# Two-layer graph attention with layer normalisation over a dense adjacency matrix

A Trainium2 kernel in raw Bass, and a series of changes to it. Each change is traced through the code, then its result is given.

The fast path runs two graph attention layers over 4096 nodes, with TensorE, VectorE, ScalarE and the sync engine each following its own program and ordered only by counting semaphores. In the prologue VectorE normalises blocks of four row tiles, TensorE transposes and projects them, and ScalarE and VectorE split the scaled values into high and low `parts`. Adjacency halves are packed into `byte_tiles`, combined by `words`, transposed by `turn` and stored in `bits` by `keep`. In 128 steps `compare`, `cut_neg` and `cut_pos` fill a ring of 12 mask pairs, which TensorE multiplies with `parts` into three accumulators in PSUM. VectorE evacuates finished tiles, and `judge` forms a verdict from the recorded bounds.

## The inputs

The reference program's inputs, by name, type and shape:

~~~text
x: float32 [4096, 128]
adj: int32 [4096, 4096]
L0_gnn_W: float32 [128, 128]
L0_gnn_a: float32 [256, 1]
L1_gnn_W: float32 [128, 128]
L1_gnn_a: float32 [256, 1]
~~~

## The kernel

This version passes the check below. Parts that the changes do not touch are left out, as marked.

~~~python
from contextlib import ExitStack
import concourse.bass as bass
from concourse import mybir
P = 128
ALPHA = 0.2
MASKED = 9.0e15
EPS = 1e-5
BYTES = 4
BITS = (0x08, 0x10, 0x20, 0x40)
BIT_VALUE = (2.0 ** -6, 2.0 ** -5, 2.0 ** -3, 2.0)
ALL_BITS = 0x78787878
N = 4096
TILES = N // P
ROWS = 4
BLOCK = ROWS * P
BLOCKS = N // BLOCK
GROUPS = N // (BYTES * P)
RING = 12
HALF = N // 2
HALVES = 2 * TILES
ADJ_RING = 4
COLS = 2 * (P + 1)
ACC_RING = 3
LOW_SCALE = 2048.0
T_MAX = 6.0
S_MAX = 50.0
V_BOUND = 10.0
DEN_UNIT = 16.0
FILL = 2.0 ** -60
TINY = 1e-30
HUGE = 1e30
ALU = mybir.AluOpType
ACT = mybir.ActivationFunctionType
AX = mybir.AxisListType
# ... lines 35 to 40 left out
U8 = mybir.dt.uint8
I8 = mybir.dt.int8
def word(bit):
    return bit * 0x01010101
def at_positions(pairs):
    table = {}
    for what, position in pairs:
        table.setdefault(position, []).append(what)
    return table
STEPS = 2 * BLOCKS * GROUPS
ORDER = list(range(71)) + [72, 73, 74, 71] + list(range(75, STEPS))
RANK = {q: i for i, q in enumerate(ORDER)}
EARLY_AT = {6: (0, 1), 7: (2, 3)}
EARLY_STEPS = 4
def dve_bytes(q):
    return (0,) if q >= 44 else ()
def act_bytes(q):
    return tuple(byte for byte in range(BYTES) if byte not in dve_bytes(q))
SIGNED = [sum(len(act_bytes(q)) for q in ORDER[:i + 1]) for i in range(STEPS)]
BELOW = [sum(len(dve_bytes(q)) for q in ORDER[:i + 1]) for i in range(STEPS)]
EARLY_TILES = 8
PACKS_DVE = {m for m in range(2 * EARLY_TILES, HALVES) if m % 2 == 0 or m % 16 == 3}
def packs_until(m):
    by_dve = sum(h in PACKS_DVE for h in range(m + 1))
    return m + 1 - by_dve, by_dve
WORDS = {n: 7 + (7 * (n - EARLY_TILES)) // 5 for n in range(EARLY_TILES, TILES)}
WORDS_AT = at_positions(WORDS.items())
KEEP_AT = at_positions((n, i + 2) for n, i in WORDS.items())
TURN_AT = at_positions((n, i - 3) for n, i in WORDS.items())
PACK_AT = at_positions((m, WORDS[m // 2] - 1) for m in range(2 * EARLY_TILES, HALVES))
EVAC = {b: (9, 10, 12, 14) for b in range(2 * BLOCKS)} | {BLOCKS - 1: (9, 10, 12, 13), BLOCKS: (12, 13, 14, 16)}
ELU = {b: (12, 16) for b in range(2 * BLOCKS)} | {BLOCKS - 1: (12, 14), BLOCKS: (15, 18)}
UPDATE = {b: (13, 17) for b in range(2 * BLOCKS)} | {BLOCKS - 1: (13, 14), BLOCKS: (16, 19)}
EVAC_AT = at_positions((ROWS * b + k, GROUPS * b + EVAC[b][k]) for b in range(2 * BLOCKS) for k in range(ROWS))
ELU_AT = at_positions((2 * b + p, GROUPS * b + ELU[b][p]) for b in range(2 * BLOCKS) for p in range(2))
UPDATE_AT = at_positions((2 * b + p, GROUPS * b + UPDATE[b][p]) for b in range(2 * BLOCKS) for p in range(2))
NORM2 = [42, 45, 48, 51, 54, 59, 65, 70]
MOMENTS2_AT = at_positions((c, i - (2 if c < 6 else 0)) for c, i in enumerate(NORM2))
ROOT2_AT = at_positions((c, i - (1 if c < 6 else 0)) for c, i in enumerate(NORM2))
NORM2_AT = at_positions(enumerate(NORM2))
TURN2_AT = at_positions((c, i - 3) for c, i in enumerate(NORM2) if c < 6)
RELU2_AT = at_positions((c, i + (2 if c < 6 else 1)) for c, i in enumerate(NORM2))
ROW2_AT = at_positions((c, i - 2) for c, i in enumerate(NORM2) if c < 6)
VALUE2_AT = at_positions((c, i - 1) for c, i in enumerate(NORM2) if c < 6)
KEEP_ROW2_AT = at_positions((c, i + (3 if c < 6 else 2)) for c, i in enumerate(NORM2))
BOUND2_AT = at_positions((c, i + (4 if c < 6 else 2)) for c, i in enumerate(NORM2))
EXP2_AT = at_positions((c, i + (5 if c < 6 else 2)) for c, i in enumerate(NORM2))
SCALE2_AT = at_positions((c, i + (5 if c < 6 else 3)) for c, i in enumerate(NORM2))
HIGH2_AT = at_positions((c, i + (6 if c < 6 else 3)) for c, i in enumerate(NORM2))
LOW2_AT = at_positions((c, i + (7 if c < 6 else 4)) for c, i in enumerate(NORM2))
FINISH2 = 75
def fast_path(nc, x_in, adj, weights, out, mem):
    with ExitStack() as ctx:
        def sem(name):
            return ctx.enter_context(nc.semaphore(name))
        def sems(name, count=2):
            return [sem(f"{name}{k}") for k in range(count)]
        x_sb, s_rows, bits, psum = mem["x_sb"], mem["s_rows"], mem["bits"], mem["psum"]
# ... lines 99 to 103 left out
        scratch = [mem["scratch0"], mem["scratch1"]]
        x_in_sem = sems("x_loaded", BLOCKS)
        w_loaded = sems("w_loaded")
        prep = sems("prep")
        n2_psum = sems("n2_psum")
        ln = sems("ln")
        root_ready = sems("root_ready")
        refined = sems("refined")
        norm_ready = sems("norm_ready")
        h_psum = sems("h_psum")
        hT_ready = sems("hT_ready")
        s_psum = sems("s_psum")
        s_kept = sems("s_kept")
        projected = sems("projected")
        bounded = sems("bounded")
        kept = sems("kept")
        exp_t = sems("exp_t")
        gained = sems("gained")
        v_scaled = sems("v_scaled")
        hi_ready = sems("hi_ready")
        parts_ready = sems("parts_ready")
        fin = sems("fin")
        mean_psum = sems("mean_psum")
        row_exp = sems("row_exp")
        weights_ready = sems("weights_ready")
        fill_ready = sems("fill_ready")
        adj_in = sems("adj_in", ADJ_RING)
        packed_act, packed_dve = sem("packed_act"), sem("packed_dve")
        words_ready = sem("words_ready")
# ... lines 133 to 139 left out
        acc_done = sem("acc_done")
        acc_read = sem("acc_read")
        ep = sem("ep")
        h_ready = sem("h_ready")
        e_neg = sem("e_neg")
        e_ready = sem("e_ready")
        up_ready = sem("up_ready")
        x_done = sem("x_done")
        stored = sem("stored")
        judging = sem("judging")
        counted = sem("counted")
        logged = sems("logged")
        weight_root_steps = sems("weight_root_steps")
        word_steps = sem("word_steps")
        LN_STEPS = 3
        def acc(t, sign):
            return psum[:, 2 * (t % ACC_RING) + sign, :]
        v_psum = psum[:, 6:8, 0:2 * (P + 2)].rearrange("p a (b f) -> p a b f", b=2)
        h_bank = [psum[:, 5, :], psum[:, 6, :]]
        norm_bank = [psum[:, 5, 0:P], psum[:, 4, 0:P]]
        s_bank = [psum[:, 5, :], psum[:, 7, :]]
        def tr(n):
            bank = 4 if n < EARLY_TILES else 6 + n % 2
            return psum[:, bank, 0:2 * P].rearrange("p (w i) -> p w i", w=2)
        def wait_packed(eng, m):
            by_act, by_dve = packs_until(m)
            if m in PACKS_DVE:
                eng.wait_ge(packed_dve, by_dve)
            else:
                eng.wait_ge(packed_act, by_act)
        def sync(sp):
            x_rows = x_in.rearrange("(c p k) f -> c p k f", p=P, k=ROWS)
            def load_x(c):
                sp.dma_start(x_sb[:, c * ROWS:(c + 1) * ROWS, :], x_rows[c, :, :, :]).then_inc(x_in_sem[c], 16)
# ... lines 174 to 193 left out
            for b in range(BLOCKS):
                for k in range(0, ROWS, 2):
                    if b < BLOCKS - 1 and k == 0:
                        continue
                    first = 0 if b < BLOCKS - 1 else k
                    sp.wait_ge(x_done, 2 * BLOCKS + 2 * b + k // 2 + 1)
                    sp.dma_start(out_rows[b, :, first:k + 2, :], x_sb[:, b * ROWS + first:b * ROWS + k + 2, :])\
# ... lines 201 to 203 left out
        def tensor_program(pe):
            def weight_norm(layer):
                pe.wait_ge(prep[layer], 1)
                nc.tensor.matmul(norm_bank[layer], ones[:, :], low[layer]["squares"], start=True, stop=True)\
                    .then_inc(n2_psum[layer], 1)
            def turn_h(layer, c):
                pe.wait_ge(norm_ready[layer], c + 1)
                if layer == 0 and c:
                    pe.wait_ge(s_kept[0], c)
                if layer == 0 and c == 0:
                    pe.wait_ge(prep[0], 4)
                if layer and c:
                    pe.wait_ge(v_scaled[1], 2 * c)
                if layer and c == 0:
                    pe.wait_ge(bits_ready, TILES)
                norm = scratch[layer]["norm"][c % len(scratch[layer]["norm"])]
                for k in range(ROWS):
                    last = nc.tensor.transpose(h_bank[layer][:, k * P:(k + 1) * P], norm[:, k * P:(k + 1) * P],
                                               ident[:, :])
                last.then_inc(h_psum[layer], 1)
# ... lines 224 to 240 left out
            def mean_value(layer):
                pe.wait_ge(fin[layer], 2)
                if layer == 0:
                    pe.wait_ge(s_kept[0], BLOCKS)
                else:
                    pe.wait_ge(v_scaled[1], 2 * BLOCKS)
                nc.tensor.matmul(h_bank[layer][:, 0:P], low[layer]["h_rep"], low[layer]["wx"][:, 0:P],
                                 start=True, stop=True).then_inc(mean_psum[layer], 1)
            def turn(n):
                pe.wait_ge(words_ready, n + 1)
                if n == 0:
                    pe.wait_ge(prep[1], 4)
                elif n < EARLY_TILES:
                    pe.wait_ge(bits_ready, n)
                else:
                    pe.wait_ge(v_scaled[0], 2 * BLOCKS)
                    pe.wait_ge(bits_ready, n - 1)
                for h in range(2):
                    last = nc.tensor.transpose(tr(n)[:, h, :], cw[n % 2][:, h, :].bitcast(F32), ident[:, :])
                last.then_inc(turned, 1)
            def multiply(t, some_groups):
                layer, b, k = t // TILES, t // ROWS, t % ROWS
                if 0 in some_groups:
                    if t == 2:
                        pe.wait_ge(fill_ready[0], 1)
                        pe.wait_ge(bits_ready, EARLY_TILES)
                    if t >= ACC_RING:
                        pe.wait_ge(acc_read, t - ACC_RING + 1)
                for g in some_groups:
                    q = b * GROUPS + g
                    if k == 0:
                        pe.wait_ge(masks_ready, RANK[q] + 1)
                        if b % BLOCKS == 0:
                            pe.wait_ge(parts_ready[layer], 2 * g + 2)
                    for byte in range(BYTES):
                        j = BYTES * g + byte
                        for sign in range(2):
                            mask = (pos_masks, neg_masks)[sign][q % RING][:, k * P:(k + 1) * P].bitcast(FP8)\
                                .rearrange("p (i b) -> p b i", b=BYTES)[:, byte, :]
                            last = nc.tensor.matmul(acc(t, sign)[:, 0:COLS], mask, parts[layer][:, j, sign, :],
                                                    start=(j == 0), stop=(j == TILES - 1 and sign == 1))
                    if k == ROWS - 1:
                        last.then_inc(consumed, 1)
                if GROUPS - 1 in some_groups:
                    if t % TILES == 0:
                        pe.wait_ge(fill_ready[layer], 1)
                    nc.tensor.matmul(acc(t, 0)[:, 0:P + 1], ones16[:, :], low[layer]["fill"], start=False, stop=True)\
                        .then_inc(acc_done, 1)
            def between(phase):
                for n in TURN_AT.get(phase, ()):
                    turn(n)
                for c in VALUE2_AT.get(phase, ()):
                    value(1, c)
                for c in ROW2_AT.get(phase, ()):
                    row(1, c)
                for c in TURN2_AT.get(phase, ()):
                    turn_h(1, c)
            first_half, second_half = range(GROUPS // 2), range(GROUPS // 2, GROUPS)
            def phases(b):
                for p, (pair, half) in enumerate(((0, first_half), (0, second_half), (2, first_half),
                                                  (2, second_half))):
                    for k in range(2):
                        between(b * GROUPS + 2 * p + k)
                        multiply(b * ROWS + pair + k, half)
            weight_norm(0)
            turn_h(0, 0)
            for c in range(BLOCKS):
                row(0, c)
                value(0, c)
                if c < BLOCKS - 1:
                    turn_h(0, c + 1)
                if c == 0:
                    weight_norm(1)
                elif c >= 2:
                    turn(c - 2)
            multiply(0, range(0, 1))
            multiply(1, range(0, 1))
            turn(EARLY_TILES - 2)
            multiply(0, range(1, 2))
            multiply(1, range(1, 2))
            mean_value(0)
            turn(EARLY_TILES - 1)
            for g in range(2, GROUPS):
                multiply(0, range(g, g + 1))
                multiply(1, range(g, g + 1))
            for phase in range(4, 8):
                between(phase)
                multiply(2 + (phase - 4) // 2, (first_half, second_half)[phase % 2])
            for b in range(1, BLOCKS - 1):
                phases(b)
            last_block = (BLOCKS - 1) * GROUPS
            for phase, (k, half) in enumerate(((0, first_half), (1, first_half), (0, second_half), (1, second_half),
                                               (2, first_half), (3, first_half), (2, second_half), (3, second_half))):
                between(last_block + phase)
                multiply(TILES - ROWS + k, half)
                if phase == 4:
                    turn_h(1, 6)
                elif phase == 5:
                    row(1, 6)
                elif phase == 6:
                    value(1, 6)
            multiply(TILES, range(0, 4))
            multiply(TILES + 1, range(0, 4))
            multiply(TILES, range(4, 6))
            turn_h(1, 7)
            multiply(TILES, range(6, 7))
            multiply(TILES + 1, range(4, 5))
            row(1, 7)
            multiply(TILES + 1, range(5, 7))
            value(1, 7)
            multiply(TILES + 2, range(0, 7))
            mean_value(1)
            for k in range(3):
                multiply(TILES + k, range(7, 8))
            multiply(TILES + 3, range(0, 8))
            for b in range(BLOCKS + 1, 2 * BLOCKS):
                phases(b)
                if b == BLOCKS + 1:
                    pe.wait_ge(judging, 2)
                    nc.tensor.matmul(psum[0:1, 6, 0:1], mem["verdict"][:, 1:2], ones[:, 0:1], start=True, stop=True)\
                        .then_inc(counted, 1)
        def scalar_program(act):
            def weight_root(layer):
                act.wait_ge(prep[layer], 5)
                nc.scalar.activation(low[layer]["n2"], low[layer]["n2"], ACT.Ln).then_inc(weight_root_steps[layer], 1)
                act.wait_ge(weight_root_steps[layer], 1)
                nc.scalar.activation(low[layer]["c_v"], low[layer]["n2"], ACT.Exp, scale=-0.5)\
                    .then_inc(weight_root_steps[layer], 1)
            def root(layer, batch, first, count):
                of = slice(first * ROWS, (first + count) * ROWS)
                rstd = low[layer]["rstd"][:, of]
                act.wait_ge(ln[layer], batch * LN_STEPS + 3)
                nc.scalar.activation(rstd, low[layer]["a_"][:, of], ACT.Ln).then_inc(logged[layer], 1)
                act.wait_ge(logged[layer], batch + 1)
                nc.scalar.activation(rstd, rstd, ACT.Exp, scale=-0.5).then_inc(root_ready[layer], 1)
            def relu(layer, c):
                act.wait_ge(h_psum[layer], c + 1)
                hTs = scratch[layer]["hT"]
                if c >= len(hTs):
                    act.wait_ge(projected[layer], c - len(hTs) + 1)
                nc.scalar.activation(hTs[c % len(hTs)], h_bank[layer], ACT.Relu,
                                     accum_out=low[layer]["h_sum"][:, c:c + 1]).then_inc(hT_ready[layer], 1)
            def keep_row(layer, c):
                act.wait_ge(s_psum[layer], c + 1)
                nc.scalar.activation(s_rows[:, c * BLOCK:(c + 1) * BLOCK], s_bank[layer], ACT.Copy)\
                    .then_inc(s_kept[layer], 1)
            def exponents(layer, c):
                act.wait_ge(bounded[layer], c + 1)
                if c >= 2:
                    act.wait_ge(v_scaled[layer], 2 * c - 2)
                e = low[layer]["exps"][c % 2]
                t_low = low[layer]["t_low"][:, c * BYTES:(c + 1) * BYTES]
                nc.scalar.activation(e[:, 0, :], t_low, ACT.Exp)
                nc.scalar.activation(e[:, 1, :], t_low, ACT.Exp, scale=ALPHA).then_inc(exp_t[layer], 1)
            def high(layer, c):
                if layer and c == 0:
                    act.wait_ge(words_ready, TILES)
                scaled = scratch[layer]["scaled"][c % len(scratch[layer]["scaled"])]
                for k in range(2):
                    act.wait_ge(v_scaled[layer], 2 * c + k + 1)
                    nc.scalar.activation(parts[layer][:, c * BYTES:(c + 1) * BYTES, k, 0:P + 1], scaled[:, k, :, :],
                                         ACT.Copy, scale=1.0 / LOW_SCALE).then_inc(hi_ready[layer], 1)
            def row_weights(layer):
                act.wait_ge(fin[layer], 4)
                w4, s_low = low[layer]["w4"], low[layer]["s_low"]
                nc.scalar.activation(w4[:, :, 0], s_low[:, 0, :], ACT.Exp, scale=1.0 - ALPHA)
                nc.scalar.activation(w4[:, :, 2], s_low[:, 1, :], ACT.Exp, scale=ALPHA - 1.0).then_inc(row_exp[layer], 1)
            def pack(m):
                tile, h = m // 2, m % 2
                if tile >= 2:
                    act.wait_ge(words_ready, tile - 1)
                act.wait_ge(adj_in[m % ADJ_RING], 16 * (m // ADJ_RING) + 16)
                nc.scalar.activation(byte_tiles[tile % 2][:, h * (HALF // 4):(h + 1) * (HALF // 4)].bitcast(U8),
                                     adj_sb[m % ADJ_RING], ACT.Relu, bias=127.0, scale=-127.0).then_inc(packed_act, 1)
            def compare(q):
                layer, b, g = q // (BLOCKS * GROUPS), (q // GROUPS) % BLOCKS, q % GROUPS
                if q >= RING:
                    act.wait_ge(consumed, q - RING + 1)
                act.wait_ge(kept[layer], g + 1)
                act.wait_ge(s_kept[layer], b + 1)
                below_t = neg_masks[q % RING].bitcast(I8).rearrange("p (i b) -> p b i", b=BYTES)
                for byte in act_bytes(q):
                    nc.scalar.activation(below_t[:, byte, :], s_rows[:, b * BLOCK:(b + 1) * BLOCK], ACT.Sign,
                                         bias=low[layer]["ts"][:, BYTES * g + byte, 0:1]).then_inc(signed, 1)
            def elu(p):
                of = slice(2 * (p % 2), 2 * (p % 2) + 2)
                act.wait_ge(h_ready, 2 * p + 2)
                if p >= 2:
                    act.wait_ge(x_done, p - 1)
                nc.scalar.activation(e_buf[:, of, :], h_buf[:, of, :], ACT.Relu, scale=-1.0).then_inc(e_neg, 1)
                act.wait_ge(e_neg, p + 1)
                nc.scalar.activation(e_buf[:, of, :], e_buf[:, of, :], ACT.Exp, scale=-1.0).then_inc(e_ready, 1)
            nc.scalar.preload_act_table_set("natural_log_exp_and_others")
            root(0, 0, 0, 1)
            weight_root(0)
            root(0, 1, 1, 1)
            relu(0, 0)
            pack(0)
            for c in range(BLOCKS):
                keep_row(0, c)
                exponents(0, c)
                if c == 1:
                    weight_root(1)
                if c == 0:
                    root(0, 2, 2, 2)
                elif c == 2:
                    root(0, 3, 4, 4)
                if c < BLOCKS - 1:
                    relu(0, c + 1)
                pack(2 * c + 1)
                high(0, c)
                if c < BLOCKS - 1:
                    pack(2 * c + 2)
                for i in EARLY_AT.get(c, ()):
                    compare(ORDER[i])
            row_weights(0)
            for i in range(EARLY_STEPS, STEPS):
                for m in PACK_AT.get(i, ()):
                    if m not in PACKS_DVE:
                        pack(m)
                for p in ELU_AT.get(i, ()):
                    elu(p)
                for c in ROOT2_AT.get(i, ()):
                    root(1, c, c, 1)
                for c in HIGH2_AT.get(i, ()):
                    high(1, c)
                for c in KEEP_ROW2_AT.get(i, ()):
                    keep_row(1, c)
                for c in EXP2_AT.get(i, ()):
                    exponents(1, c)
                for c in RELU2_AT.get(i, ()):
                    relu(1, c)
                if i == FINISH2:
                    row_weights(1)
                compare(ORDER[i])
            for i in range(STEPS, STEPS + 2 * GROUPS + 2):
                for p in ELU_AT.get(i, ()):
                    elu(p)
        def vector_program(dve):
            def square_weights(layer):
                w = low[layer]["w"]
                dve.wait_ge(w_loaded[layer], 32)
                nc.vector.tensor_tensor(low[layer]["squares"], w, w, ALU.mult).then_inc(prep[layer], 1)
            def logit_weights(layer):
                nc.vector.tensor_tensor(low[layer]["products"].rearrange("p (c f) -> p c f", c=2),
                                        low[layer]["a"].rearrange("p (c f) -> p c f", c=2),
                                        low[layer]["w"].unsqueeze(1).broadcast_to([P, 2, P]), ALU.mult)\
                    .then_inc(prep[layer], 1)
                dve.wait_ge(prep[layer], 2)
                nc.vector.reduce_sum(low[layer]["wa"], low[layer]["products"].rearrange("p (c f) -> p c f", c=2),
                                     AX.X).then_inc(prep[layer], 1)
            def largest_norm(layer):
                n2 = low[layer]["n2"]
                dve.wait_ge(n2_psum[layer], 1)
                nc.vector.reduce_max(n2, norm_bank[layer], AX.X).then_inc(prep[layer], 1)
                dve.wait_ge(prep[layer], 4)
                nc.vector.tensor_scalar(mem["bad"][:, 2 * layer:2 * layer + 1], n2, HUGE, None, ALU.is_le)
                nc.vector.tensor_scalar(n2, n2, TINY, None, ALU.max).then_inc(prep[layer], 1)
            def value_weights(layer):
                c_v, k_v, wa, wx = (low[layer][name] for name in ("c_v", "k_v", "wa", "wx"))
                nc.vector.tensor_copy(wx[:, P:P + 1], wa[:, 1:2])
                nc.vector.tensor_copy(wx[:, P + 1:P + 2], wa[:, 0:1])
                nc.vector.tensor_copy(low[layer]["wa1_rep"], wa[:, 0:1].broadcast_to([P, P])).then_inc(prep[layer], 1)
                dve.wait_ge(weight_root_steps[layer], 2)
                nc.vector.tensor_scalar(wx[:, 0:P], low[layer]["w"], c_v, V_BOUND, ALU.mult, ALU.mult)\
                    .then_inc(prep[layer], 1)
                nc.vector.reciprocal(k_v, c_v).then_inc(prep[layer], 1)
                dve.wait_ge(prep[layer], 8)
                nc.vector.tensor_scalar(k_v, k_v, DEN_UNIT / V_BOUND, None, ALU.mult).then_inc(prep[layer], 1)
            def moments(layer, batch, first, count):
                of = slice(first * ROWS, (first + count) * ROWS)
                stats, mv = low[layer]["stats"], low[layer]["mv"]
                for t in range(of.start, of.stop):
                    if layer == 0 and t % ROWS == 0:
                        dve.wait_ge(x_in_sem[t // ROWS], 16)
                    if layer and t % ROWS == 0:
                        dve.wait_ge(x_done, 2 * (t // ROWS) + 2)
                    last = nc.vector.bn_stats(stats[:, t % len_stats, :], x_sb[:, t, :])
                last.then_inc(ln[layer], 1)
                dve.wait_ge(ln[layer], batch * LN_STEPS + 1)
                for t in range(of.start, of.stop):
                    last = nc.vector.bn_aggr(mv[:, t, :], stats[:, t % len_stats, :])
                last.then_inc(ln[layer], 1)
                dve.wait_ge(ln[layer], batch * LN_STEPS + 2)
                nc.vector.tensor_scalar(low[layer]["a_"][:, of], mv[:, of, 1], EPS, None, ALU.add)\
                    .then_inc(ln[layer], 1)
            def refine(layer, batch, first, count):
                of = slice(first * ROWS, (first + count) * ROWS)
                a, q, rstd = low[layer]["a_"][:, of], low[layer]["q"][:, of], low[layer]["rstd"][:, of]
                dve.wait_ge(root_ready[layer], batch + 1)
                nc.vector.scalar_tensor_tensor(q, rstd, -0.5, rstd, ALU.mult, ALU.mult).then_inc(refined[layer], 1)
                dve.wait_ge(refined[layer], batch * LN_STEPS + 1)
                nc.vector.tensor_tensor(q, q, a, ALU.mult).then_inc(refined[layer], 1)
                dve.wait_ge(refined[layer], batch * LN_STEPS + 2)
                nc.vector.scalar_tensor_tensor(rstd, q, 1.5, rstd, ALU.add, ALU.mult).then_inc(refined[layer], 1)
            len_stats = 16
            def normalise(layer, c, batches):
                norms = scratch[layer]["norm"]
                dve.wait_ge(refined[layer], batches * LN_STEPS)
                if c >= len(norms):
                    dve.wait_ge(h_psum[layer], c - len(norms) + 1)
                if layer and c == 0:
                    dve.wait_ge(turned, TILES)
                for k in range(ROWS):
                    t = c * ROWS + k
                    last = nc.vector.tensor_scalar(norms[c % len(norms)][:, k * P:(k + 1) * P], x_sb[:, t, :],
                                                   low[layer]["mv"][:, t, 0:1], low[layer]["rstd"][:, t:t + 1],
                                                   ALU.subtract, ALU.mult)
                last.then_inc(norm_ready[layer], 1)
            def bound(layer, c):
                of = slice(c * BYTES, (c + 1) * BYTES)
                ts_of = v_psum[:, :, :, P:P + 2]
                t_of = v_psum[:, :, :, P]
                dve.wait_ge(projected[layer], c + 1)
                nc.vector.tensor_scalar(low[layer]["t_low"][:, of].rearrange("p (a b) -> p a b", a=2), t_of,
                                        T_MAX, -T_MAX, ALU.min, ALU.max).then_inc(bounded[layer], 1)
                nc.vector.tensor_scalar(low[layer]["neg_t"][:, of].rearrange("p (a b) -> p a b", a=2), t_of, -1.0, None,
                                        ALU.mult)
                nc.vector.tensor_copy(low[layer]["ts"][:, of, :].rearrange("p (a b) s -> p a b s", a=2), ts_of)\
                    .then_inc(kept[layer], 1)
# ... lines 561 to 575 left out
            def lower(layer, c):
                scaled = scratch[layer]["scaled"][c % len(scratch[layer]["scaled"])]
                j = slice(c * BYTES, (c + 1) * BYTES)
                for k in range(2):
                    dve.wait_ge(hi_ready[layer], 2 * c + k + 1)
                    nc.vector.scalar_tensor_tensor(parts[layer][:, j, k, P + 1:COLS], parts[layer][:, j, k, 0:P + 1],
                                                   -LOW_SCALE, scaled[:, k, :, :], ALU.mult, ALU.add)\
                        .then_inc(parts_ready[layer], 1)
# ... lines 584 to 616 left out
            def row_factors(layer):
# ... lines 618 to 624 left out
                nc.vector.tensor_scalar(w4k, w4, of["k_v"], None, ALU.mult).then_inc(weights_ready[layer], 1)
            def pack(m):
                tile, h = m // 2, m % 2
                if tile >= 2:
                    dve.wait_ge(words_ready, tile - 1)
                dve.wait_ge(adj_in[m % ADJ_RING], 16 * (m // ADJ_RING) + 16)
                nc.vector.tensor_scalar(byte_tiles[tile % 2][:, h * (HALF // 4):(h + 1) * (HALF // 4)].bitcast(U8),
                                        adj_sb[m % ADJ_RING], 0, 120.0, ALU.is_le, ALU.mult).then_inc(packed_dve, 1)
            def words(n):
                came = byte_tiles[n % 2].rearrange("p (h s i) -> p h s i", h=2, s=4).bitcast(U32)
                for m in (2 * n, 2 * n + 1):
                    wait_packed(dve, m)
                if n >= 2:
                    dve.wait_ge(turned, n - 1)
                nc.vector.tensor_scalar(cw[n % 2], came[:, :, 0, :], word(BITS[0]), None, ALU.bitwise_and)\
                    .then_inc(word_steps, 1)
                for s in range(1, 4):
                    dve.wait_ge(word_steps, 3 * n + s)
                    nc.vector.scalar_tensor_tensor(cw[n % 2], came[:, :, s, :], word(BITS[s]), cw[n % 2],
                                                   ALU.bitwise_and, ALU.bitwise_or)\
                        .then_inc(word_steps if s < 3 else words_ready, 1)
            def keep(n):
                dve.wait_ge(turned, n + 1)
                nc.vector.tensor_scalar(bits[:, :, n * P:(n + 1) * P], tr(n).bitcast(U32), ALL_BITS, None,
                                        ALU.bitwise_xor).then_inc(bits_ready, 1)
            def compare(i):
                q = ORDER[i]
                layer, b, g = q // (BLOCKS * GROUPS), (q // GROUPS) % BLOCKS, q % GROUPS
                if dve_bytes(q):
                    if q >= RING:
                        dve.wait_ge(consumed, q - RING + 1)
                    dve.wait_ge(kept[layer], g + 1)
                    dve.wait_ge(s_kept[layer], b + 1)
                below_t = neg_masks[q % RING].bitcast(U8).rearrange("p (i b) -> p b i", b=BYTES)
                for byte in dve_bytes(q):
                    j = BYTES * g + byte
                    nc.vector.tensor_scalar(below_t[:, byte, :], s_rows[:, b * BLOCK:(b + 1) * BLOCK],
                                            low[layer]["neg_t"][:, j:j + 1], float(BITS[g % 4]), ALU.is_lt, ALU.mult)\
                        .then_inc(below, 1)
            def cut_neg(i):
                q = ORDER[i]
                b, g = (q // GROUPS) % BLOCKS, q % GROUPS
                neg = neg_masks[q % RING]
                if q < BLOCKS * GROUPS and g == 0:
                    dve.wait_ge(bits_ready, ROWS * b + ROWS)
                dve.wait_ge(signed, SIGNED[i])
                if dve_bytes(q):
                    dve.wait_ge(below, BELOW[i])
                nc.vector.scalar_tensor_tensor(neg, neg, word(BITS[g % 4]), bits[:, g // 4, b * BLOCK:(b + 1) * BLOCK],
                                               ALU.bitwise_and, ALU.bitwise_and).then_inc(neg_ready, 1)
            def cut_pos(i):
                q = ORDER[i]
                b, g = (q // GROUPS) % BLOCKS, q % GROUPS
                dve.wait_ge(neg_ready, i + 1)
                nc.vector.scalar_tensor_tensor(pos_masks[q % RING], bits[:, g // 4, b * BLOCK:(b + 1) * BLOCK],
                                               word(BITS[g % 4]), neg_masks[q % RING],
                                               ALU.bitwise_and, ALU.bitwise_xor).then_inc(masks_ready, 1)
            EP = 5
# ... lines 683 to 722 left out
                nc.vector.tensor_tensor(x_sb[:, tiles, :], x_sb[:, tiles, :], e_buf[:, 2 * (p % 2):2 * (p % 2) + 2, :],
                                        ALU.add).then_inc(x_done, 1)
            def judge():
                verdict = mem["verdict"]
                dve.wait_ge(fin[1], 7)
                nc.vector.tensor_reduce(verdict[:, 0:1], mem["bad"][:, :], axis=AX.X, op=ALU.min).then_inc(judging, 1)
                dve.wait_ge(judging, 1)
                nc.vector.tensor_scalar(verdict[:, 1:2], verdict[:, 0:1], -1.0, 1.0, ALU.mult, ALU.add)\
                    .then_inc(judging, 1)
            def evacuate(t):
                for step in (weigh_sums, add_sums, invert, factors, average, sum_signs, sum_halves):
                    step(t)
            moments(0, 0, 0, 1)
            square_weights(0)
            logit_weights(0)
            refine(0, 0, 0, 1)
            normalise(0, 0, 1)
            largest_norm(0)
            moments(0, 1, 1, 1)
            value_weights(0)
            refine(0, 1, 1, 1)
            normalise(0, 1, 2)
            for c in range(BLOCKS):
                if c >= 3:
                    keep(c - 3)
                bound(0, c)
                if c == 0:
                    square_weights(1)
                    logit_weights(1)
                elif c == 1:
                    largest_norm(1)
                elif c == 4:
                    value_weights(1)
                if c == 0:
                    moments(0, 2, 2, 2)
                elif c == 2:
                    moments(0, 3, 4, 4)
                if c:
                    words(c - 1)
                scale(0, c)
                if c == 0:
                    refine(0, 2, 2, 2)
                elif c == 2:
                    refine(0, 3, 4, 4)
                if c + 2 < BLOCKS:
                    normalise(0, c + 2, 3 if c + 2 < 4 else 4)
                lower(0, c)
                for i in EARLY_AT.get(c, ()):
                    compare(i)
                    cut_neg(i)
                    cut_pos(i)
            keep(EARLY_TILES - 3)
            words(EARLY_TILES - 1)
            finish(0)
            keep(EARLY_TILES - 2)
            fill_rows(0)
            row_factors(0)
            for i in range(EARLY_STEPS, STEPS):
                for p in UPDATE_AT.get(i, ()):
                    elu(p)
                for p in UPDATE_AT.get(i, ()):
                    update(p)
                if i == EARLY_STEPS:
                    keep(EARLY_TILES - 1)
                for n in KEEP_AT.get(i, ()):
                    keep(n)
                for m in PACK_AT.get(i, ()):
                    if m in PACKS_DVE:
                        pack(m)
                for n in WORDS_AT.get(i, ()):
                    words(n)
                if i == FINISH2 + 1:
                    row_factors(1)
                    judge()
                for t in EVAC_AT.get(i, ()):
                    evacuate(t)
                for c in LOW2_AT.get(i, ()):
                    lower(1, c)
                for c in SCALE2_AT.get(i, ()):
                    scale(1, c)
                for c in BOUND2_AT.get(i, ()):
                    bound(1, c)
                for c in MOMENTS2_AT.get(i, ()):
                    moments(1, c, c, 1)
                for c in NORM2_AT.get(i, ()):
                    refine(1, c, c, 1)
                    normalise(1, c, c + 1)
                if i == FINISH2:
                    finish(1)
                    fill_rows(1)
                compare(i)
                cut_neg(i)
                cut_pos(i)
            for i in range(STEPS, STEPS + 2 * GROUPS + 2):
                for t in EVAC_AT.get(i, ()):
                    evacuate(t)
                for p in UPDATE_AT.get(i, ()):
                    elu(p)
                    update(p)
# ... lines 822 to 826 left out
            def _(sp):
                sync(sp)
            @block.tensor
            def _(pe):
                tensor_program(pe)
            @block.scalar
            def _(act):
                scalar_program(act)
            @block.vector
            def _(dve):
                vector_program(dve)
def general_layer(nc, layer, x_in, adj, w_in, a_in, out, x_sb, ident, room, psum):
    n = adj.shape[0]
    tiles = n // P
    with ExitStack() as ctx:
        def sem(name):
            return ctx.enter_context(nc.semaphore(f"general{layer}_{name}"))
        at = [0, 0]
        def take(words, part=1):
            at[part] += words
            return room[part][:, at[part] - words:at[part]]
# ... lines 848 to 893 left out
        SC_STEPS, EP_STEPS = 8, 6
        groups = tiles // 4
        with nc.Block() as block:
# ... lines 897 to 912 left out
            def _(pe):
                pe.wait_ge(loaded, 48 if layer == 0 else 32)
                pe.wait_ge(wa_steps, 4)
                with pe.Fori(0, tiles) as i:
# ... lines 917 to 959 left out
            def _(dve):
                def run(count, base, signal, ops):
                    for k, op in enumerate(ops):
                        op().then_inc(signal, 1)
                        dve.wait_ge(signal, base + (count + k + 1))
                dve.wait_ge(loaded, 48 if layer == 0 else 32)
                for c in range(2):
                    nc.vector.tensor_tensor(products[:, c * P:(c + 1) * P], w_ext[:, 0:P], a_rep[:, c * P:(c + 1) * P],
# ... lines 968 to 1024 left out
def build(nc, x, adj, w0, a0, w1, a1, out):
    assert tuple(adj.shape) == (N, N)
    with ExitStack() as ctx:
        def sb(name, shape, dtype):
            return ctx.enter_context(nc.sbuf_tensor(name, shape, dtype))
        def sem(name):
            return ctx.enter_context(nc.semaphore(name))
# ... lines 1032 to 1046 left out
        room = sb("room", [P, part_words + mask_words + adj_words + byte_words], F32)
        def split(words):
            return words.bitcast(F16).rearrange("p (t k c) -> p t k c", t=TILES, k=2)
        ring = room[:, part_words:part_words + mask_words]
# ... lines 1051 to 1066 left out
        late = adj_room[:, part_words:]
        def scaled_in(words):
            return words.rearrange("p (k b f) -> p k b f", k=2, b=BYTES)
        mem["scratch0"] = {
# ... lines 1071 to 1081 left out
        at = [0]
        def take(words):
            at[0] += words
            return small[:, at[0] - words:at[0]]
# ... lines 1086 to 1104 left out
        mem["psum"] = psum = ctx.enter_context(nc.psum_tensor("psum", [P, 8, 512], F32))
# ... lines 1106 to 1123 left out
INPUTS = ["x", "adj", "L0_gnn_W", "L0_gnn_a", "L1_gnn_W", "L1_gnn_a"]
def kernel(**inputs):
# ... lines 1126 to 1130 left out
    for name in INPUTS:
        arrays[f"in_{name}"] = np.ascontiguousarray(inputs[name])
        a = arrays[f"in_{name}"]
        args.append(nc.dram_tensor(f"in_{name}", a.shape, mybir.dt.from_np(a.dtype), kind="ExternalInput").ap())
    shape = inputs["x"].shape
    args.append(nc.dram_tensor("out_x", shape, F32, kind="ExternalOutput").ap())
# ... lines 1137 to 1140 left out
~~~

## The check

Each version is built for the chip and then run in the instruction-level simulator with its race detector on. The run must end, and the outputs must be finite and agree with the reference within bounds. A version can fail by a data race (a PSUM bank conflict among them), a semaphore race, a deadlock, NaN or inf, wrong values, a read of memory that it has not written, or a refusal by the build. The simulator fills memory that was never written with NaN and refuses most reads of bytes that still belong to an earlier tile.

## Change 1, to the kernel above

~~~diff
--- before.py
+++ after.py
@@ -501,7 +501,7 @@
                 nc.vector.tensor_copy(wx[:, P:P + 1], wa[:, 1:2])
                 nc.vector.tensor_copy(wx[:, P + 1:P + 2], wa[:, 0:1])
                 nc.vector.tensor_copy(low[layer]["wa1_rep"], wa[:, 0:1].broadcast_to([P, P])).then_inc(prep[layer], 1)
-                dve.wait_ge(weight_root_steps[layer], 2)
+                dve.wait_ge(root_ready[layer], 1)
                 nc.vector.tensor_scalar(wx[:, 0:P], low[layer]["w"], c_v, V_BOUND, ALU.mult, ALU.mult)\
                     .then_inc(prep[layer], 1)
                 nc.vector.reciprocal(k_v, c_v).then_inc(prep[layer], 1)
@@ -527,7 +527,7 @@
             def refine(layer, batch, first, count):
                 of = slice(first * ROWS, (first + count) * ROWS)
                 a, q, rstd = low[layer]["a_"][:, of], low[layer]["q"][:, of], low[layer]["rstd"][:, of]
-                dve.wait_ge(root_ready[layer], batch + 1)
+                dve.wait_ge(root_ready[layer], batch + 2)
                 nc.vector.scalar_tensor_tensor(q, rstd, -0.5, rstd, ALU.mult, ALU.mult).then_inc(refined[layer], 1)
                 dve.wait_ge(refined[layer], batch * LN_STEPS + 1)
                 nc.vector.tensor_tensor(q, q, a, ALU.mult).then_inc(refined[layer], 1)
@@ -732,13 +732,13 @@
             def evacuate(t):
                 for step in (weigh_sums, add_sums, invert, factors, average, sum_signs, sum_halves):
                     step(t)
-            moments(0, 0, 0, 1)
             square_weights(0)
             logit_weights(0)
+            moments(0, 0, 0, 1)
+            largest_norm(0)
+            moments(0, 1, 1, 1)
             refine(0, 0, 0, 1)
             normalise(0, 0, 1)
-            largest_norm(0)
-            moments(0, 1, 1, 1)
             value_weights(0)
             refine(0, 1, 1, 1)
             normalise(0, 1, 2)
~~~

The change makes value_weights wait for root_ready at 1 instead of weight_root_steps at 2, raises the root_ready count in refine by one, and moves largest_norm(0) and moments(0, 1, 1, 1) ahead of refine(0, 0, 0, 1). Two things are to be checked: whether c_v is written before value_weights reads it, and whether every root_ready count awaited in refine is reached by increments that do not depend on that refine.

`c_v` is written by the Exp in `weight_root`, which still increments `weight_root_steps[layer]`. In layer 0 `value_weights(0)` stands behind `refine(0, 0, 0, 1)`, which waits for `root_ready[0]` at 2. That second increment belongs to `root(0, 1, 1, 1)`, behind `weight_root(0)` on ScalarE, whose queue is strict FIFO by the Trainium skill ("PSUM — Partial Sum Buffer"). In layer 1 only `root(1, c, c, 1)` raises `root_ready[1]`, and the moments it needs come from the step loop, behind `value_weights(1)`. That is a circle too, but it lies in iteration 4 of the prologue loop.

`refine(0, 1, 1, 1)` comes before that loop and awaits `batch + 2`, which is 3. `root(0, 0, 0, 1)` and `root(0, 1, 1, 1)` supply two. The third is `root(0, 2, 2, 2)`, behind `exponents(0, 0)`, which waits for `bounded[0]` at 1. Only `bound(0, 0)` supplies that, and VectorE issues it after `refine(0, 1, 1, 1)`. `normalise(0, 1, 2)` is stuck as well, so `turn_h(0, 1)` never sees `norm_ready[0]` at 2. The circle is closed.

Verdict: it deadlocks.

Result: the version deadlocked.

~~~text
DeadlockException: Deadlock detected!
simulate(): machine quiescent with 29 timeline(s) still parked — deadlock:
  core 0 I-248: parked on SemWait { wait: SyncWait { sync_type: semaphore, id: 122, ant_name: Some("norm_ready0"), wait_mode: sem_ge_imm, wait_value: Some(2), wait_reg: None }, receive_overhead_ns: 12 }
  core 0 I-4996: parked on SemWait { wait: SyncWait { sync_type: semaphore, id: 134, ant_name: Some("bounded0"), wait_mode: sem_ge_imm, wait_value: Some(1), wait_reg: None }, receive_overhead_ns: 8 }
  core 0 I-4997: parked on DeviceAcquire { device: Engine { engine: Activation, component: WAIT_STAGE }, role: OTHER, parts: DeviceParts { mask: 65535, mode: 0 } }
  core 0 I-4999: parked on DeviceAcquire { device: Engine { engine: Activation, component: WAIT_STAGE }, role: OTHER, parts: DeviceParts { mask: 65535, mode: 0 } }
[cut]
~~~

## Change 2, to the kernel above

~~~diff
--- before.py
+++ after.py
@@ -447,11 +447,11 @@
                     root(0, 3, 4, 4)
                 if c < BLOCKS - 1:
                     relu(0, c + 1)
-                pack(2 * c + 1)
                 high(0, c)
-                if c < BLOCKS - 1:
+                if c < EARLY_TILES - 1:
                     pack(2 * c + 2)
-                for i in EARLY_AT.get(c, ()):
+                    pack(2 * c + 3)
+                for i in {5: (0,), 6: (1, 2), 7: (3, 4)}.get(c, ()):
                     compare(ORDER[i])
             row_weights(0)
             for i in range(EARLY_STEPS, STEPS):
~~~

The change drops pack(2 * c + 1) from the ScalarE loop, issues pack(2 * c + 2) and pack(2 * c + 3) together after high, and starts ScalarE's early compares at c of 5, listing five steps. Two things are to be checked: whether each half tile is packed once, so packed_act matches the counts of wait_packed, and whether ScalarE compares each step once, so signed matches SIGNED.

`pack(0)` stands before the loop, and `pack(2 * c + 2)` with `pack(2 * c + 3)` for c from 0 to 6 covers halves 2 to 15. `PACK_AT` begins at half 16, so half 1 is packed nowhere. `packed_act` is only a count: for halves 0 and 1 `words(0)` waits for 1 and 2, and `pack(0)` and `pack(2)` supply both. `pack(2)` writes `byte_tiles[1]`.

`words(0)`, in VectorE's iteration 1, therefore proceeds and reads `came[:, :, 0, :]` of `byte_tiles[0]` for both values of `h`. The half with `h` of 1 is the one that `pack(1)` would have filled, so bytes of `room` are read unwritten. A chip would take whatever those bytes held as adjacency.

ScalarE's early list names steps 0 to 4, while `EARLY_STEPS` stays 4, so `compare(ORDER[4])` is issued twice. `signed` then runs four ahead of `SIGNED`, and the second pass rewrites `neg_masks[4]` while `cut_neg(4)` is free to run. This second fault lies after ScalarE's prologue loop, so the read in `words(0)` is met first.

Verdict: it reads memory that it has not written, or goes out of bounds.

Result: the version read memory that it had not written, or went out of bounds.

~~~text
RuntimeError: Attempt to read data for sbuf tensor room (id: 15) accessed memory that's partially uninitialized
~~~

## Change 3, to the kernel above

~~~diff
--- before.py
+++ after.py
@@ -50,8 +50,7 @@
 STEPS = 2 * BLOCKS * GROUPS
 ORDER = list(range(71)) + [72, 73, 74, 71] + list(range(75, STEPS))
 RANK = {q: i for i, q in enumerate(ORDER)}
-EARLY_AT = {6: (0, 1), 7: (2, 3)}
-EARLY_STEPS = 4
+EARLY_STEPS = 5
 def dve_bytes(q):
     return (0,) if q >= 44 else ()
 def act_bytes(q):
@@ -362,16 +361,16 @@
         def scalar_program(act):
             def weight_root(layer):
                 act.wait_ge(prep[layer], 5)
-                nc.scalar.activation(low[layer]["n2"], low[layer]["n2"], ACT.Ln).then_inc(weight_root_steps[layer], 1)
-                act.wait_ge(weight_root_steps[layer], 1)
+                nc.scalar.activation(low[layer]["n2"], low[layer]["n2"], ACT.Ln).then_inc(logged[layer], 1)
+                act.wait_ge(logged[layer], 1)
                 nc.scalar.activation(low[layer]["c_v"], low[layer]["n2"], ACT.Exp, scale=-0.5)\
-                    .then_inc(weight_root_steps[layer], 1)
+                    .then_inc(root_ready[layer], 1)
             def root(layer, batch, first, count):
                 of = slice(first * ROWS, (first + count) * ROWS)
                 rstd = low[layer]["rstd"][:, of]
                 act.wait_ge(ln[layer], batch * LN_STEPS + 3)
                 nc.scalar.activation(rstd, low[layer]["a_"][:, of], ACT.Ln).then_inc(logged[layer], 1)
-                act.wait_ge(logged[layer], batch + 1)
+                act.wait_ge(logged[layer], batch + 2)
                 nc.scalar.activation(rstd, rstd, ACT.Exp, scale=-0.5).then_inc(root_ready[layer], 1)
             def relu(layer, c):
                 act.wait_ge(h_psum[layer], c + 1)
@@ -431,11 +430,12 @@
                 act.wait_ge(e_neg, p + 1)
                 nc.scalar.activation(e_buf[:, of, :], e_buf[:, of, :], ACT.Exp, scale=-1.0).then_inc(e_ready, 1)
             nc.scalar.preload_act_table_set("natural_log_exp_and_others")
+            weight_root(0)
             root(0, 0, 0, 1)
-            weight_root(0)
             root(0, 1, 1, 1)
+            for m in range(2):
+                pack(m)
             relu(0, 0)
-            pack(0)
             for c in range(BLOCKS):
                 keep_row(0, c)
                 exponents(0, c)
@@ -447,11 +447,11 @@
                     root(0, 3, 4, 4)
                 if c < BLOCKS - 1:
                     relu(0, c + 1)
-                pack(2 * c + 1)
                 high(0, c)
-                if c < BLOCKS - 1:
+                if c < EARLY_TILES - 1:
                     pack(2 * c + 2)
-                for i in EARLY_AT.get(c, ()):
+                    pack(2 * c + 3)
+                for i in {5: (0,), 6: (1, 2), 7: (3, 4)}.get(c, ()):
                     compare(ORDER[i])
             row_weights(0)
             for i in range(EARLY_STEPS, STEPS):
@@ -501,7 +501,7 @@
                 nc.vector.tensor_copy(wx[:, P:P + 1], wa[:, 1:2])
                 nc.vector.tensor_copy(wx[:, P + 1:P + 2], wa[:, 0:1])
                 nc.vector.tensor_copy(low[layer]["wa1_rep"], wa[:, 0:1].broadcast_to([P, P])).then_inc(prep[layer], 1)
-                dve.wait_ge(weight_root_steps[layer], 2)
+                dve.wait_ge(root_ready[layer], 1)
                 nc.vector.tensor_scalar(wx[:, 0:P], low[layer]["w"], c_v, V_BOUND, ALU.mult, ALU.mult)\
                     .then_inc(prep[layer], 1)
                 nc.vector.reciprocal(k_v, c_v).then_inc(prep[layer], 1)
@@ -527,7 +527,7 @@
             def refine(layer, batch, first, count):
                 of = slice(first * ROWS, (first + count) * ROWS)
                 a, q, rstd = low[layer]["a_"][:, of], low[layer]["q"][:, of], low[layer]["rstd"][:, of]
-                dve.wait_ge(root_ready[layer], batch + 1)
+                dve.wait_ge(root_ready[layer], batch + 2)
                 nc.vector.scalar_tensor_tensor(q, rstd, -0.5, rstd, ALU.mult, ALU.mult).then_inc(refined[layer], 1)
                 dve.wait_ge(refined[layer], batch * LN_STEPS + 1)
                 nc.vector.tensor_tensor(q, q, a, ALU.mult).then_inc(refined[layer], 1)
@@ -732,19 +732,17 @@
             def evacuate(t):
                 for step in (weigh_sums, add_sums, invert, factors, average, sum_signs, sum_halves):
                     step(t)
-            moments(0, 0, 0, 1)
             square_weights(0)
             logit_weights(0)
+            moments(0, 0, 0, 1)
+            largest_norm(0)
+            moments(0, 1, 1, 1)
             refine(0, 0, 0, 1)
             normalise(0, 0, 1)
-            largest_norm(0)
-            moments(0, 1, 1, 1)
             value_weights(0)
             refine(0, 1, 1, 1)
             normalise(0, 1, 2)
             for c in range(BLOCKS):
-                if c >= 3:
-                    keep(c - 3)
                 bound(0, c)
                 if c == 0:
                     square_weights(1)
@@ -757,8 +755,7 @@
                     moments(0, 2, 2, 2)
                 elif c == 2:
                     moments(0, 3, 4, 4)
-                if c:
-                    words(c - 1)
+                words(c)
                 scale(0, c)
                 if c == 0:
                     refine(0, 2, 2, 2)
@@ -766,13 +763,13 @@
                     refine(0, 3, 4, 4)
                 if c + 2 < BLOCKS:
                     normalise(0, c + 2, 3 if c + 2 < 4 else 4)
+                if c >= 2:
+                    keep(c - 2)
                 lower(0, c)
-                for i in EARLY_AT.get(c, ()):
+                for i in {5: (0,), 6: (1, 2), 7: (3, 4)}.get(c, ()):
                     compare(i)
                     cut_neg(i)
                     cut_pos(i)
-            keep(EARLY_TILES - 3)
-            words(EARLY_TILES - 1)
             finish(0)
             keep(EARLY_TILES - 2)
             fill_rows(0)
~~~

The change counts weight_root on logged and root_ready, runs it first, makes five steps early on both engines, and moves packs, words and keep earlier in the prologue. Two things are to be checked: whether every count of logged and root_ready stands for the intended write in both layers, and whether the waits of words(c) and keep(c - 2) on packed_act and turned are met without later VectorE work.

ScalarE issues `weight_root(0)`, `root(0, 0, 0, 1)` and `root(0, 1, 1, 1)`, so count 1 of `logged[0]` and `root_ready[0]` is the weight root and `batch + 2` is that batch. `weight_root(1)` runs in iteration 1, ahead of every `root(1, c, c, 1)`, so layer 1 numbers alike. `largest_norm(0)` and both `moments` precede `refine(0, 0, 0, 1)`, so `prep[0]` at 5 and `ln[0]` at 3 and 6 are reached first.

`words(c)` needs `packed_act` at 2c + 2. Tile 0 is packed before the loop, tile c in ScalarE's iteration c - 1, behind `high(0, c - 1)`, fed by `scale(0, c - 1)`; its `words_ready` count comes from `words(c - 2)`. `words(c)` and `keep(c - 2)` need `turned` at c - 1, from `turn(c - 2)`. For c of 2 that turn awaits `words(0)` and `prep[1]` at 4, from `largest_norm(1)` in iteration 1; from c of 3 it awaits `words(c - 2)` and `keep(c - 3)`, in VectorE's iterations c - 2 and c - 1. Ahead of it on TensorE, `turn_h(0, c + 1)` needs `norm_ready[0]` at c + 2, also from VectorE's iteration c - 1, and `s_kept[0]` at c + 1, from ScalarE's `keep_row(0, c)`.

Both engines list steps 0 to 4 early and resume at `EARLY_STEPS` of 5. `keep(3)` in iteration 5 gives the `bits_ready` of 4 that `cut_neg(0)` awaits.

Verdict: it passes the check.

Result: the version passed the check.

## Change 4, on top of change 3

~~~diff
--- before.py
+++ after.py
@@ -148,7 +148,6 @@
         judging = sem("judging")
         counted = sem("counted")
         logged = sems("logged")
-        weight_root_steps = sems("weight_root_steps")
         word_steps = sem("word_steps")
         LN_STEPS = 3
         def acc(t, sign):
@@ -310,16 +309,14 @@
                     turn_h(0, c + 1)
                 if c == 0:
                     weight_norm(1)
-                elif c >= 2:
-                    turn(c - 2)
-            multiply(0, range(0, 1))
-            multiply(1, range(0, 1))
-            turn(EARLY_TILES - 2)
-            multiply(0, range(1, 2))
-            multiply(1, range(1, 2))
+                else:
+                    turn(c - 1)
+                for g in {6: (0,), 7: (1, 2)}.get(c, ()):
+                    multiply(0, range(g, g + 1))
+                    multiply(1, range(g, g + 1))
             mean_value(0)
             turn(EARLY_TILES - 1)
-            for g in range(2, GROUPS):
+            for g in range(3, GROUPS):
                 multiply(0, range(g, g + 1))
                 multiply(1, range(g, g + 1))
             for phase in range(4, 8):
~~~

The change removes the weight_root_steps semaphores, issues turn(c - 1) in iteration c of TensorE's first loop, and moves the multiplies of groups 0 to 2 into its last two iterations. Two things are to be checked: whether the words_ready and bits_ready counts awaited by turn(c - 1) are reached without later TensorE work, and whether the moved multiplies find their masks_ready and parts_ready counts reachable there.

`turn(c - 1)` awaits `words_ready` at c, from `words(c - 1)` in VectorE's iteration c - 1. `turn(0)` also awaits `prep[1]` at 4, from `largest_norm(1)` in iteration 1. From c of 2 the other count is `bits_ready` at c - 1, from `keep(c - 2)` in VectorE's iteration c. `words(c)` and `keep(c - 2)` there need `turned` at c - 1, which `turn(c - 2)` gave one TensorE iteration earlier. `row(0, c)`, `value(0, c)` and `turn_h(0, c + 1)` are issued ahead of `turn(c - 1)`, so no circle forms.

Group 0 in iteration 6 needs `masks_ready` at 1, from `cut_pos(0)` in VectorE's iteration 5. Groups 1 and 2 in iteration 7 need 2 and 3, from iteration 6. `parts_ready[0]` at 2, 4 and 6 comes from `lower(0, 0)` to `lower(0, 2)`. Tiles 0 and 1 accumulate in banks 0 to 3, while `tr`, `h_bank[0]` and `v_psum` use 4 to 7. The Trainium skill ("PSUM — Partial Sum Buffer") confines a clear to one bank, so the split sums survive. Nothing uses `weight_root_steps` any longer.

Verdict: it passes the check.

Result: the version passed the check.
